# A change to a kernel

A Trainium2 kernel in Tile for eight cores. Each change is traced through the code before it is run; then its result is given, and at the end why.

## The inputs

From the reference program:

~~~python
kernel_name = 'mk_seq_postln_d2_jaxref_r8_a2d4ea'
~~~

The reference program's inputs, by name, type and shape, before any split over the cores:

~~~text
L0_attn_x: bfloat16 [8, 256, 256]
L0_attn_W_in: bfloat16 [1024, 256]
L0_attn_conv_w: bfloat16 [512, 1, 4]
L0_attn_conv_b: bfloat16 [512]
L0_attn_W_out: bfloat16 [256, 512]
L0_attn_W_mlp1: bfloat16 [1024, 256]
L0_attn_W_mlp2: bfloat16 [256, 1024]
L0_ffn_gate_w: bfloat16 [32, 256]
L0_ffn_Wg: bfloat16 [32, 256, 96]
L0_ffn_Wu: bfloat16 [32, 256, 96]
L0_ffn_Wd: bfloat16 [32, 96, 256]
L0_ffn_cWg: bfloat16 [16, 256, 128]
L0_ffn_cWu: bfloat16 [16, 256, 128]
L0_ffn_cWd: bfloat16 [16, 128, 256]
L1_attn_Wq: bfloat16 [256, 2048]
L1_attn_bq: bfloat16 [2048]
L1_attn_Wk: bfloat16 [256, 512]
L1_attn_bk: bfloat16 [512]
L1_attn_Wv: bfloat16 [256, 512]
L1_attn_bv: bfloat16 [512]
L1_attn_Wo: bfloat16 [2048, 256]
L1_attn_bo: bfloat16 [256]
L1_ffn_gate_weight: bfloat16 [16, 256]
L1_ffn_gate_up_weights: bfloat16 [16, 352, 256]
L1_ffn_down_weights: bfloat16 [16, 256, 176]
L1_ffn_shared_gate_up: bfloat16 [704, 256]
L1_ffn_shared_down: bfloat16 [256, 352]
~~~

## The kernel

This version passes the check below. Parts that the changes do not touch are left out, as marked.

~~~python
import contextlib
import concourse.bass as bass
import concourse.tile as tile
from concourse import mybir
F32 = mybir.dt.float32
F16 = mybir.dt.float16
BF16 = mybir.dt.bfloat16
ACT = mybir.ActivationFunctionType
ALU = mybir.AluOpType
AX = mybir.AxisListType
ENG = mybir.EngineType
PSUM = bass.MemoryType.PSUM
CHIP = [list(range(8))]
HALF = (slice(0, 128), slice(128, 256))
# ... lines 15 to 26 left out
class _K:
    def __init__(self, tc, ins, outs):
        self.tc, self.nc, self.ins, self.outs = tc, tc.nc, ins, outs
    def run(self):
        tc = self.tc
        with contextlib.ExitStack() as st:
            self.const = st.enter_context(tc.tile_pool(name="const", bufs=1))
            self.wt = st.enter_context(tc.tile_pool(name="wt", bufs=1))
# ... lines 35 to 41 stand in the diff
            self.loads()
            self.stage_a()
# ... lines 44 to 51 stand in the diff
        nc, ins, const, wt, act = self.nc, self.ins, self.const, self.wt, self.act
        nc.scalar.preload_act_table(ACT.Silu)
        x2 = const.tile([128, 2, 256], BF16, name="x")
        nc.sync.dma_start(out=x2[:], in_=ins["L0_attn_x"][0].rearrange("(t p) d -> p t d", t=2))
        self.x = [x2[:, t, :] for t in range(2)]
        wa = wt.tile([128, 7168], BF16, tag="wa", name="wa")
        self.w_in = wa[:, 0:2048].rearrange("p (k e) -> p k e", k=2)
        self.w_out = wa[:, 2048:3072].rearrange("p (k e) -> p k e", k=4)
        self.w_m1 = wa[:, 3072:5120].rearrange("p (k e) -> p k e", k=2)
        self.w_m2 = wa[:, 5120:7168].rearrange("p (k e) -> p k e", k=8)
        for q in range(2):
            nc.sync.dma_start_transpose(out=self.w_in[:, :, q * 512:(q + 1) * 512],
                                        in_=ins["L0_attn_W_in"][q * 512:(q + 1) * 512, :])
        nc.sync.dma_start_transpose(out=self.w_out, in_=ins["L0_attn_W_out"][:, :])
        nc.sync.dma_start_transpose(out=self.w_m1, in_=ins["L0_attn_W_mlp1"][:, :])
        nc.sync.dma_start_transpose(out=self.w_m2, in_=ins["L0_attn_W_mlp2"][:, :])
        self.idh = const.tile([128, 128], F16, name="idh")
        self.idb = const.tile([128, 128], BF16, name="idb")
        self.id2 = const.tile([128, 2, 128], F16, name="id2")
        self.mhalf = const.tile([128, 2], F32, name="mhalf")
        rows = const.tile([32, 128], BF16, name="rows")
# ... lines 73 to 79 stand in the diff
        for t in (self.idb, self.idh):
            nc.vector.memset(t[:], 1.0)
            nc.gpsimd.affine_select(out=t[:], in_=t[:], pattern=[[-1, 128]], compare_op=ALU.is_equal,
                                    fill=0.0, base=0, channel_multiplier=1)
        for t in range(2):
            nc.gpsimd.tensor_copy(self.id2[:, t, :], self.idh[:])
        nc.scalar.dma_start(out=cw16[:], in_=ins["L0_attn_conv_w"].rearrange("(j p) o c -> p j (o c)", p=128))
        nc.gpsimd.dma_start(out=rows[0:4, :], in_=ins["L0_attn_conv_b"].rearrange("(j p) -> j p", p=128))
        stg = act.tile([128, 10240], BF16, tag="cwb", name="stg")
        rawB = stg[:, 0:1536].rearrange("p (a c) -> p a c", a=4)
        self.mineB = [act.tile([128, n, 4, 128], BF16, name=f"mineB{q}") for q, n in enumerate((1, 2, 2))]
        for gu, nw in enumerate(("L0_ffn_Wg", "L0_ffn_Wu")):
            for k in range(2):
                nc.sync.dma_start(out=rawB[:, gu * 2 + k, :].rearrange("p (e i) -> p e i", e=4),
                                  in_=ins[nw][:, k * 128:(k + 1) * 128, :].rearrange("e p i -> p e i"))
        for gu, ns in enumerate(("L0_ffn_cWg", "L0_ffn_cWu")):
            for c in range(2):
                nc.sync.dma_start(out=self.mineB[2][:, c, gu * 2:gu * 2 + 2, :],
                                  in_=ins[ns][c].rearrange("(k p) i -> p k i", k=2))
        self.rawB, self.small = rawB, (rows, cw16, g0, g1)
    def loads_d(self):
        nc, ins, wt, act = self.nc, self.ins, self.wt, self.act
# ... lines 102 to 104 left out
        for dst, src in ((self.rawD, ins["L1_ffn_gate_up_weights"].rearrange("e r h -> (e r) h")),
                         (self.rawS, ins["L1_ffn_shared_gate_up"])):
            nc.sync.dma_start(out=dst[:, 0:5, :], in_=src[0:640, :].rearrange("(c p) h -> p c h", p=128))
            nc.sync.dma_start(out=dst[0:64, 5, :], in_=src[640:704, :])
        dn = self.dn = raw[0:32, 3072:6272]
        dsrc = ins["L1_ffn_down_weights"].rearrange("e h i -> h e i")
# ... lines 111 to 113 left out
        nc.sync.dma_start(out=dn[:, 2816:3168], in_=ins["L1_ffn_shared_down"][:, :])
# ... lines 115 to 137 left out
        ps = bank()
# ... lines 139 to 142 left out
    def diags(self, js, eng):
# ... lines 144 to 146 left out
        for j in js:
            for c in range(4):
                dst, w = self.diag[j // 2][:, j % 2, c, :], self.conv_w[:, j, c:c + 1]
# ... lines 150 to 153 left out
    def smalls1(self):
        nc, const = self.nc, self.const
        rows, cw16, g0, g1 = self.small
        ps = self.ptr.tile([128, 1024], BF16, tag="trp", name="trp")
        nc.tensor.transpose(ps[:, 0:32], rows[:], self.idb[0:32, 0:32])
        self.vecs = const.tile([128, 32], F32, name="vecs")
        nc.vector.tensor_copy(self.vecs[:], ps[:, 0:32])
    def smalls2(self):
        nc, const, ins = self.nc, self.const, self.ins
        rows, cw16, g0, g1 = self.small
        self.gw0 = const.tile([128, 2, 32], BF16, name="gw0")
        self.gw1 = const.tile([128, 2, 16], BF16, name="gw1")
        ps = self.ptr.tile([128, 1024], BF16, tag="trp", name="trp")
# ... lines 167 to 171 left out
        self.qscale = float(1.0 / (128.0 ** 0.5))
        self.bqs = const.tile([128, 16], F32, name="bqs")
        nc.vector.tensor_scalar(self.bqs[:], self.vecs[:, 4:20], self.qscale, None, op0=ALU.mult)
    def gather_b(self):
        nc, wt = self.nc, self.wt
        def pack(n, q):
            return lambda: nc.gpsimd.tensor_copy(self.mineB[n][:, q - n], self.rawB[:, :, q * 128:(q + 1) * 128])
        self.Bt = [wt.tile([128, 8, n, 4, 128], BF16, tag=f"b{q}", name=f"B{q}") for q, n in enumerate((1, 2, 2))]
        self.send(self.Bt, self.mineB, ["p n a i -> p (n a i)"] * 3, ["p r n a i -> p r (n a i)"] * 3, ["R p f -> S p R f"] * 3,
                  [(pack(0, 0),), (pack(1, 1), pack(1, 2)), ()])
    def gather_d(self):
# ... lines 183 to 186 left out
        self.send([self.D, self.Dr, self.wdT], [self.mineD, self.mineDr, self.mineWd],
                  ["p e k g i -> p (e k g i)", "p k g e i -> p (k g) (e i)", "p j h -> p (j h)"],
                  ["p r e a i -> p r (e a i)", "p a r i -> p a r i", "p r f -> p r f"],
                  ["R p f -> S p R f", "R p a i -> S p a R i", "R p f -> S p R f"], [()] * 3)
    def send(self, dst, src, spat, dpat, pats, prep):
        with self.tc.collective(replica_groups=CHIP, shared_outs=[d[:] for d in dst], sems=len(dst)) as cc:
            incs = []
            for sem, d, s, sp, dp, p, pre in zip(cc.sems, dst, src, spat, dpat, pats, prep):
                for f in pre:
                    f()
                incs.append(cc.remote_dma_broadcast_einops(d[:].rearrange(dp), s[:].rearrange(sp), remote_sem=sem, repeat=p))
            for sem, inc, d in zip(cc.sems, incs, dst):
                cc.wait_inc(sem, inc, acquire=[d[:]])
    def loads_b2(self):
        nc, ins, wt = self.nc, self.ins, self.wt
# ... lines 202 to 205 left out
        nc.sync.dma_start(out=self.wd[:], in_=ins["L0_ffn_Wd"].rearrange("e i h -> (e i) h").rearrange("(j p) h -> p j h", p=128))
        nc.sync.dma_start(out=self.cwd[:], in_=ins["L0_ffn_cWd"].rearrange("e p h -> p e h"))
    def loads_c(self):
        nc, ins, wt = self.nc, self.ins, self.wt
        self.wk = wt.tile([128, 2, 512], BF16, name="wk")
        self.wv = wt.tile([128, 2, 512], BF16, name="wv")
        self.wq = wt.tile([128, 2, 2048], BF16, name="wq")
        self.wo = wt.tile([128, 16, 256], BF16, name="wo")
        nc.sync.dma_start(out=self.bv[:], in_=ins["L1_attn_bv"].rearrange("(o d) -> o d", o=1).to_broadcast([128, 512]))
        for w, nm in ((self.wk, "Wk"), (self.wv, "Wv"), (self.wq, "Wq")):
            nc.sync.dma_start(out=w[:], in_=ins["L1_attn_" + nm].rearrange("(p k) c -> p k c", k=2))
        nc.sync.dma_start(out=self.wo[:], in_=ins["L1_attn_Wo"].rearrange("(h p) c -> p h c", p=128))
    def trans(self, src16, dst, t, inter=False, eng=None):
        nc = self.nc
        ps = self.ptr.tile([128, 2, 128], F16, tag="trp", name="trh")
        for k in range(2):
            s = src16.rearrange("t (p k) -> t k p", k=2)[:, k, :] if inter else src16[:, k * 128:(k + 1) * 128]
            nc.tensor.transpose(ps[:, k, :], s, self.idh[:])
        if eng is nc.scalar:
# ... lines 225 to 241 stand in the diff
        v = tmp.tile([128, 1], F32, name="rs_v")
# ... lines 243 to 269 stand in the diff
        ss = tmp.tile([128, 2], F32, name="ss")
        sq0, sq1 = (tmp.tile([128, 256], F32, tag="x2", name="sq") for _ in range(2))
        nc.vector.scalar_tensor_tensor(sq0[:], self.x[0], 1.0, self.x[0], op0=ALU.mult, op1=ALU.mult, accum_out=ss[:, 0:1])
        nc.scalar.activation(sq1[:], self.x[1], ACT.Square, accum_out=ss[:, 1:2])
        rows, cw16, g0, g1 = self.small
        ins = self.ins
        self.conv_w = self.const.tile([128, 4, 4], F32, name="conv_w")
        nc.vector.tensor_copy(self.conv_w[:], cw16[:])
        nc.scalar.dma_start(out=rows[20:24, :], in_=ins["L1_attn_bk"].rearrange("(j p) -> j p", p=128))
        v = tmp.tile([128, 2], F32, name="rx_v")
        nc.vector.tensor_scalar(v[:], ss[:], 1e-24, 1.0 / 256, op0=ALU.max, op1=ALU.mult)
        rx = tmp.tile([128, 2], F32, name="rx")
        nc.gpsimd.tensor_tensor(rx[:], v[:], self.mhalf[:], op=ALU.pow)
        hi = [tmp.tile([128, 256], F16, name="h_hi") for t in range(2)]
        lo = [tmp.tile([128, 256], F16, name="h_lo") for t in range(2)]
        for t in range(2):
            nc.vector.tensor_scalar(hi[t][:], self.x[t], rx[:, t:t + 1], None, op0=ALU.mult)
        for t in range(2):
            nc.vector.scalar_tensor_tensor(lo[t][:], self.x[t], rx[:, t:t + 1], hi[t][:], op0=ALU.mult, op1=ALU.subtract)
        self.diags((1,), nc.gpsimd)
        self.diags((3,), nc.scalar)
        for t in range(2):
            self.trans(hi[t][:], hT[0], t, eng=nc.scalar)
        self.diags((2,), nc.vector)
        nc.scalar.dma_start(out=rows[4:20, :], in_=ins["L1_attn_bq"].rearrange("(j p) -> j p", p=128))
        for t in range(2):
            self.trans(lo[t][:], hT[1], t)
        self.diags((0,), nc.vector)
        def proj(dst, e0):
            for p in range(2):
                for k in range(2):
                    self.mm(dst, self.w_in[:, k, e0:e0 + 128], hT[p][:, k, :], p + k == 0, p + k == 2)
        xp = {}
        xh = self.wt.tile([128, 2, 4, 260], F16, tag="wq", name="xh")
        nc.gpsimd.memset(xh[:, :, :, 0:4], 0.0)
        def split(b):
            for j in (2 * b, 2 * b + 1):
                nc.scalar.copy(xh[:, 0, j, 4:260], xp[b][:, j % 2, :])
                nc.vector.tensor_tensor(xh[:, 1, j, 4:260], xp[b][:, j % 2, :], xh[:, 0, j, 4:260], op=ALU.subtract)
        def conv(b):
            cv = self.mm4("cv")
            for j in (2 * b, 2 * b + 1):
                n = 0
                for p in range(2):
                    for c in range(4):
                        self.mm(cv[:, j % 2, :], self.diag[j // 2][:, j % 2, c, :], xh[:, p, j, c + 1:c + 257], n == 0, n == 7)
                        n += 1
            return cv
        szx = self.wt.tile([128, 2, 4, 256], F32, tag="wo", name="szx")
        sz, sx = szx[:, 0], szx[:, 1]
        yf = [act.tile([128, 256], F32, tag=f"oT{j}", name=f"yf{j}") for j in range(4)]
        ys = [act.tile([128, 2, 256], F16, tag=f"oT{4 + j}", name=f"ys{j}") for j in range(4)]
        def gate(b, cv, z):
            js = slice(2 * b, 2 * b + 2)
            nc.scalar.activation(sz[:, js, :], z[:], ACT.Silu)
            for j in (2 * b, 2 * b + 1):
                nc.scalar.activation(sx[:, j, :], cv[:, j % 2, :], ACT.Silu, bias=self.vecs[:, j:j + 1])
            for j in (2 * b, 2 * b + 1):
                nc.vector.tensor_tensor(ys[j][:, 0, :], sx[:, j, :], sz[:, j, :], op=ALU.mult)
                nc.vector.tensor_tensor(yf[j][:], sx[:, j, :], sz[:, j, :], op=ALU.mult)
                nc.vector.tensor_tensor(ys[j][:, 1, :], yf[j][:], ys[j][:, 0, :], op=ALU.subtract)
        for b in (1, 0):
            xp[b] = self.mm4("xp")
# ... lines 333 to 336 left out
        za = self.mm4("za")
        for q in range(2):
            proj(za[:, q, :], 512 + (2 + q) * 128)
        split(0)
        cva = conv(1)
        zb = self.mm4("zb")
        for q in range(2):
            proj(zb[:, q, :], 512 + q * 128)
        cvb = conv(0)
        gate(1, cva, za)
# ... lines 347 to 353 stand in the diff
        po = [self.pacc.tile([128, 256], F32, tag="acc_ps", name="po") for _ in range(2)]
        n = 0
        for j in (2, 3, 0, 1):
            for y in range(2):
                for t in range(2):
                    self.mm(po[t][:], ys[j][:, y, HALF[t]], self.w_out[:, j, :], n == 0, n == 7)
                n += 1
        x1 = [act.tile([128, 256], F32, tag=f"xB{t}", name=f"x1_{t}") for t in range(2)]
        xx1 = [act.tile([128, 256], F32, tag=f"V{t}", name=f"xx1_{t}") for t in range(2)]
        h2 = [tmp.tile([128, 256], F16, tag="h_hi", name="h2") for t in range(2)]
        for t in range(2):
            nc.vector.tensor_tensor(h2[t][:], po[t][:], self.x[t], op=ALU.add)
        for t in range(2):
            self.trans(h2[t][:], h2T, t, eng=(nc.vector, nc.scalar)[t])
        for t in range(2):
            nc.vector.tensor_tensor(x1[t][:], po[t][:], self.x[t], op=ALU.add)
        ss2 = tmp.tile([128, 2], F32, name="ss2")
        for t in range(2):
            nc.gpsimd.tensor_tensor(xx1[t][:], x1[t][:], self.x[t], op=ALU.add)
            sq = tmp.tile([128, 256], F32, tag="x2", name="sq")
            nc.scalar.activation(sq[:], x1[t][:], ACT.Square, accum_out=ss2[:, t:t + 1])
# ... lines 375 to 381 stand in the diff
                        self.mm(ps[:, q, :], self.w_m1[:, k, e0:e0 + 128], h2T[:, k, HALF[t]], k == 0, k == 1)
                if b:
                    nc.scalar.activation(rl[t][:, 4 * b:4 * b + 4, :], ps[:], ACT.Relu)
                else:
                    nc.vector.tensor_scalar(rl[t][:, 0:4, :], ps[:], 0.0, None, op0=ALU.max)
        v2 = tmp.tile([128, 2], F32, name="rx_v")
        nc.vector.tensor_scalar(v2[:], ss2[:], 1e-24, 1.0 / 256, op0=ALU.max, op1=ALU.mult)
# ... lines 389 to 406 stand in the diff
            n = 0
            for src in srcs:
                for k in range(2):
                    self.mm(lg[:, t, 0:E], src[:, k, HALF[t]], gw[:, k, :], n == 0, n == 2 * len(srcs) - 1)
                    n += 1
        return lg
    def route_1(self, lg, E):
        nc, tmp = self.nc, self.tmp
        m8 = tmp.tile([128, 2, 8], F32, name="m8")
        nb = tmp.tile([128, 2], F32, name="nb")
        for t in range(2):
            nc.vector.max(m8[:, t, :], lg[:, t, 0:E])
        nc.vector.tensor_scalar(nb[:], m8[:, :, 0], -0.5, None, op0=ALU.mult)
        th = tmp.tile([128, 2, E], F32, name="th")
# ... lines 421 to 431 stand in the diff
        if renorm:
            nc.vector.scalar_tensor_tensor(ex[:], th[:], 1.0, den[:], op0=ALU.add, op1=ALU.mult)
        for t in range(2):
            if not renorm:
                nc.vector.scalar_tensor_tensor(ex[:, t], th[:, t], 1.0, den[:, t], op0=ALU.add, op1=ALU.mult, accum_out=sm[:, t:t + 1])
            nc.vector.scalar_tensor_tensor(mk[:, t], lg[:, t, 0:E], m8[:, t, 3:4], ex[:, t], op0=ALU.is_ge, op1=ALU.mult,
                                           **(dict(accum_out=sm[:, t:t + 1]) if renorm else {}))
        rs = tmp.tile([128, 2], F32, name="rsum")
        nc.vector.reciprocal(rs[:], sm[:])
        return mk, rs
    def route_t(self, cwh, n, dst):
        nc = self.nc
        ps = self.ptr.tile([48, 256], F16, tag="trp", name="cwp")
        for t in range(2):
            nc.tensor.transpose(ps[0:n, HALF[t]], cwh[:, t, 0:n], self.idh[:])
        nc.vector.tensor_copy(dst, ps[0:n, :])
    def gu_alloc(self, jj):
        g, u = self.mm4("g"), self.mm4("u")
        return g, u
    def gu_mm(self, jj, w, gu, col, xT, ts):
        for i, dst in enumerate(gu):
            for q in range(w):
                for k in range(2):
                    self.mm(dst[:, q, ts], col(jj * 2 + q, i, k), xT[:, k, ts], k == 0, k == 1)
    def gu_act(self, jj, w, gu, name):
        nc = self.nc
        sg = self.tmp.tile([128, 2, 256], F16, tag="PT", name="sg", bufs=3)
        nc.scalar.activation(sg[:, 0:w], gu[0][:, 0:w], ACT.Silu)
        at = self.act.tile([128, 2, 256], F16, tag=f"a{jj}", name=f"{name}{jj}")
        nc.vector.tensor_tensor(at[:, 0:w], sg[:, 0:w], gu[1][:, 0:w], op=ALU.mult)
        return at
    def ffn(self, ntile, ncw, col, xT, name, route, cwb_of, first_mult, per):
        nc = self.nc
        npair = (ntile + 1) // 2
        a, done = [], 0
        ncp = (ncw + 1) // 2
        def mult(upto):
            nonlocal done
# ... lines 470 to 476 stand in the diff
        for t in range(2):
            self.gu_mm(0, 2, g0, col, xT, HALF[t])
            self.gu_mm(1, 2, g1, col, xT, HALF[t])
        for jj in range(npair):
            w = min(2, ntile - 2 * jj)
            if jj < 2:
                gu = (g0, g1)[jj]
            else:
                gu = self.gu_alloc(jj)
                self.gu_mm(jj, w, gu, col, xT, full)
            a.append(self.gu_act(jj, w, gu, name))
            if jj in route:
                route[jj]()
            if jj >= first_mult:
# ... lines 491 to 511 stand in the diff
            nc.vector.tensor_tensor(sp[:], pair[:, :, :, 0], pair[:, :, :, 1], op=ALU.add)
            for t in range(2):
                nc.vector.tensor_scalar(cwh[:, t, 0:32], mk[:, t], rs[:, t:t + 1], None, op0=ALU.mult)
                nc.vector.tensor_scalar(cwh[:, t, 32:48].rearrange("p (c r) -> p r c", c=2), sp[:, t].rearrange("p (r c) -> p r c", c=2),
                                        rs[:, t:t + 1], 0.05, op0=ALU.mult, op1=ALU.mult)
            S["cwh"] = cwh
        def r2():
            cwT = act.tile([48, 256], F16, name="cwT")
            self.route_t(S["cwh"], 48, cwT[:])
            cwd_ = self.dram.tile([48, 256], F16, name="cwdram")
            nc.sync.dma_start(out=cwd_[:], in_=cwT[:])
            cwb = act.tile([128, 40, 256], F16, tag="cwb", name="cwb")
            big = cwd_[0:32].rearrange("(m f) t -> f m t", f=4)
            dst = cwb[:, 0:24, :].rearrange("p (r m) t -> p r m t", r=3)
            for r, p0, p1, f in ((0, 0, 96, 0), (0, 96, 128, 1), (1, 0, 64, 1), (1, 64, 128, 2), (2, 0, 32, 2), (2, 32, 128, 3)):
                nc.sync.dma_start(out=dst[p0:p1, r], in_=big[f:f + 1].to_broadcast([p1 - p0, 8, 256]))
            nc.sync.dma_start(out=cwb[:, 24:40, :], in_=cwd_[32:48].rearrange("(o c) t -> o c t", o=1).to_broadcast([128, 16, 256]))
            S["cwb"] = cwb
            self.loads_c()
            self.loads_d()
        def col(j, gu, k):
            if j < 8:
# ... lines 534 to 579 stand in the diff
            self.mm(self.qps[p][:, q, ts], self.wq[:, k, h * 128:(h + 1) * 128], self.xBT[:, k, ts], k == 0, k == 1)
    def stage_c(self):
# ... lines 582 to 616 stand in the diff
            nc.vector.tensor_reduce(nm[:], Ss[h][:], axis=AX.X, op=ALU.max, negate=True)
            Ps[h] = tmp.tile([128, 2, 256], F16, name="P", bufs=5)
            sms[h] = tmp.tile([128, 2], F32, name="psm", bufs=5)
            for t in range(2):
                nc.scalar.activation(Ps[h][:, t, :], Ss[h][:, t, :], ACT.Exp, bias=nm[:, t:t + 1], accum_out=sms[h][:, t:t + 1])
        def st_R(h):
            rs = tmp.tile([128, 2], F32, name="prs", bufs=4)
            nc.vector.reciprocal(rs[:], sms[h][:])
            dg[h] = tmp.tile([128, 2, 128], F16, name="dg", bufs=4)
            nc.gpsimd.tensor_tensor(dg[h][:], self.id2[:], rs[:].rearrange("p (t o) -> p t o", o=1).to_broadcast([128, 2, 128]), op=ALU.mult)
        def st_T(h):
            pT = self.ptr.tile([128, 2, 256], F32, tag="trp", name="pTp")
            for t in range(2):
                for kt in range(2):
                    self.mm(pT[:, kt, HALF[t]], Ps[h][:, t, HALF[kt]], dg[h][:, t, :], True, True)
            PTs[h] = tmp.tile([128, 2, 256], F16, name="PT", bufs=3)
# ... lines 633 to 635 left out
                nc.vector.tensor_copy(PTs[h][:], pT[:])
        def st_V(h):
            kv = h // 4
            if h % 2 == 0:
                pos[h // 2] = self.pacc.tile([128, 2, 256], F32, tag="acc_ps", name="po")
            for kt in range(2):
                self.mm(pos[h // 2][:, h % 2, :], V[kt][:, kv * 128:(kv + 1) * 128], PTs[h][:, kt, :], kt == 0, kt == 1)
            if h % 2:
# ... lines 644 to 697 stand in the diff
        def r0():
# ... lines 699 to 705 stand in the diff
                                        rs[:, t:t + 1], None, op0=ALU.mult)
            S["cwh"] = cwh
        def r2():
            cwT = act.tile([16, 256], F16, name="cwT1")
            self.route_t(S["cwh"], 16, cwT[:])
            cwx = self.dram.tile([16, 256], F16, name="cwx")
            nc.sync.dma_start(out=cwx[:], in_=cwT[:])
            cwb = act.tile([128, 40, 256], F16, tag="cwb", name="cwb1")
            for e in range(2):
                nc.sync.dma_start(out=cwb[:, e * 8:e * 8 + 8, :],
                                  in_=cwx[e * 8:e * 8 + 8].rearrange("(o e) t -> o e t", o=1).to_broadcast([128, 8, 256]))
            rem = cwb[:, 16:22, :].rearrange("p (d m) t -> p m d t", d=2)
            src = cwx[:].rearrange("(e d r) t -> e r d t", e=2, d=2)
            n = 0
            for m in range(3):
                for e in range(8):
                    lo, hi = max(e * 48 - m * 128, 0), min(e * 48 + 48 - m * 128, 128)
                    if lo < hi:
                        n += 1
                        (nc.sync if n % 2 else nc.gpsimd).dma_start(out=rem[lo:hi, m], in_=src[e % 2, e // 2:e // 2 + 1].to_broadcast([hi - lo, 2, 256]))
            S["cwb"] = cwb
        def col(j, gu, k):
            if j < 16:
                return self.D[:, j % 8, j // 8, k * 2 + gu, :]
            if j < 22:
                return self.Dr[:, k * 2 + gu].rearrange("p r i -> p (r i)")[:, (j - 16) * 128:(j - 15) * 128]
            return self.shT[gu][:, k, (j - 22) * 128:(j - 21) * 128]
# ... lines 733 to 753 stand in the diff
~~~

## The check

Each version is built for the chip and then run in the instruction-level simulator with its race detector on. The run must end, and the outputs must be finite and agree with the reference within bounds. A version can fail by a data race, a semaphore race, a deadlock, NaN or inf, wrong values, a read of memory that it has not written, or a refusal by the build. The simulator fills memory that was never written with NaN and refuses most reads of bytes that still belong to an earlier tile. Tile gives a tile its slot at its first write; tiles of one tag take their slots in the order in which the code first writes them, while other ready work may be reordered; a deadlock over slots is found when the kernel is built.

## Change 1, to the kernel above

~~~diff
--- before.py
+++ after.py
@@ -35,7 +35,8 @@
             self.act = st.enter_context(tc.tile_pool(name="act", bufs=1))
             self.tmp = st.enter_context(tc.tile_pool(name="tmp", bufs=2))
             self.dram = st.enter_context(tc.tile_pool(name="dram", bufs=1, space=bass.MemoryType.DRAM))
-            self.pmm = st.enter_context(tc.tile_pool(name="pmm", bufs=4, space=PSUM))
+            self.pmm = st.enter_context(tc.tile_pool(name="pmm", bufs=1, space=PSUM))
+            self.nmm = 0
             self.pacc = st.enter_context(tc.tile_pool(name="pacc", bufs=2, space=PSUM))
             self.ptr = st.enter_context(tc.tile_pool(name="ptr", bufs=2, space=PSUM))
             st.enter_context(tc.manual_schedule(engines={ENG.PE, ENG.Activation, ENG.DVE, ENG.Pool, ENG.SP}))
@@ -44,8 +45,11 @@
             self.stage_b()
             self.stage_c()
             self.stage_d()
-    def mm4(self, name="mm"):
-        return self.pmm.tile([128, 2, 256], F32, tag="mm", name=name)
+    def mm4(self, name="mm", tag=None, shape=(128, 2, 256)):
+        if tag is None:
+            tag = "mx" if self.nmm % 4 == 3 else "mm"
+            self.nmm += 1
+        return self.pmm.tile(list(shape), F32, tag=tag, bufs=3 if tag == "mm" else 1, name=name)
     def mm(self, out, lhsT, rhs, start, stop):
         self.nc.tensor.matmul(out, lhsT, rhs, start=start, stop=stop)
     def loads(self):
@@ -73,7 +77,9 @@
         cw16 = const.tile([128, 4, 4], BF16, name="cw16")
         g0 = const.tile([32, 256], BF16, name="g0")
         g1 = const.tile([16, 256], BF16, name="g1")
-        self.bo = const.tile([128, 256], BF16, name="bo")
+        self.bo = const.tile([1, 256], BF16, name="bo")
+        self.ones = const.tile([1, 128], BF16, name="ones")
+        nc.vector.memset(self.ones[:], 1.0)
         self.bv = const.tile([128, 512], BF16, name="bv")
         nc.vector.memset(rows[:], 0.0)
         nc.vector.memset(self.mhalf[:], -0.5)
@@ -225,17 +231,11 @@
             nc.scalar.copy(dst[:, :, HALF[t]], ps[:])
         else:
             nc.vector.tensor_copy(dst[:, :, HALF[t]], ps[:])
-    def norm_add(self, ps, resid, scale=None):
-        nc, tmp = self.nc, self.tmp
-        x2 = tmp.tile([128, 256], F32, name="x2")
-        if scale is None:
-            nc.vector.tensor_tensor(x2[:], ps, resid[:], op=ALU.add)
-        else:
-            nc.vector.scalar_tensor_tensor(x2[:], ps, scale, resid[:], op0=ALU.mult, op1=ALU.add)
-        st = tmp.tile([128, 6], F32, name="bnst")
-        nc.vector.bn_stats(st[:], x2[:])
-        return x2, st
-    def norm_rs(self, x2, st):
+    def norm_sum(self, src):
+        st = self.tmp.tile([128, 6], F32, name="bnst")
+        self.nc.vector.bn_stats(st[:], src)
+        return self.norm_rs(src, st)
+    def norm_rs(self, src, st):
         nc, tmp = self.nc, self.tmp
         mv = tmp.tile([128, 2], F32, name="bnmv")
         nc.vector.bn_aggr(mv[:], st[:])
@@ -243,27 +243,36 @@
         nc.vector.tensor_scalar(v[:], mv[:, 1:2], 1e-5, None, op0=ALU.add)
         r = tmp.tile([128, 1], F32, name="rs_r")
         nc.gpsimd.tensor_tensor(r[:], v[:], self.mhalf[:, 0:1], op=ALU.pow)
-        return x2, mv, r
-    def norm_sum(self, ps, resid, scale=None):
-        return self.norm_rs(*self.norm_add(ps, resid, scale))
-    def norm2(self, ps, resid, scale, dst):
-        hi = [self.tmp.tile([128, 256], F16, tag="h_lo", name="sp_hi") for t in range(2)]
-        s0 = self.norm_sum(ps[0], resid[0], scale[0])
-        a1 = self.norm_add(ps[1], resid[1], scale[1])
+        return src, mv, r
+    def norm_hi(self, s, out):
+        src, mv, r = s
+        self.nc.vector.tensor_scalar(out, src, mv[:, 0:1], r[:], op0=ALU.subtract, op1=ALU.mult)
+    def norm_lo(self, s, hi, lo):
+        nc = self.nc
+        src, mv, r = s
+        nmr = self.tmp.tile([128, 1], F32, name="nmr")
+        nc.vector.tensor_scalar(nmr[:], mv[:, 0:1], r[:], -1.0, op0=ALU.mult, op1=ALU.mult)
+        full = self.tmp.tile([128, 256], F32, name="full")
+        nc.scalar.activation(full[:], src, ACT.Identity, scale=r[:], bias=nmr[:])
+        nc.gpsimd.tensor_tensor(lo, full[:], hi, op=ALU.subtract)
+    def norm2(self, srcs, hi, dst, pre=None):
+        pre = pre or (lambda t: None)
+        pre(0)
+        s0 = self.norm_sum(srcs[0])
+        pre(1)
+        st = self.tmp.tile([128, 6], F32, name="bnst")
+        self.nc.vector.bn_stats(st[:], srcs[1])
         self.norm_hi(s0, hi[0][:])
-        s1 = self.norm_rs(*a1)
+        s1 = self.norm_rs(srcs[1], st)
         self.trans(hi[0][:], dst, 0)
         self.norm_hi(s1, hi[1][:])
         self.trans(hi[1][:], dst, 1)
-        return [s0, s1], hi
-    def norm_hi(self, s, out):
-        x2, mv, r = s
-        self.nc.vector.tensor_scalar(out, x2[:], mv[:, 0:1], r[:], op0=ALU.subtract, op1=ALU.mult)
-    def norm_full(self, s, out):
-        x2, mv, r = s
-        nmr = self.tmp.tile([128, 1], F32, name="nmr")
-        self.nc.vector.tensor_scalar(nmr[:], mv[:, 0:1], r[:], -1.0, op0=ALU.mult, op1=ALU.mult)
-        self.nc.scalar.activation(out, x2[:], ACT.Identity, scale=r[:], bias=nmr[:])
+        return [s0, s1]
+    def res(self, nm):
+        return [[self.act.tile([128, 256], F16, tag=f"r{nm}{p}{t}", name=f"r{nm}{p}{t}") for t in range(2)] for p in "hl"]
+    def add_res(self, ps, rs, t, start=True):
+        for i, p in enumerate(rs):
+            self.mm(ps, self.idh[:], p[t][:], start and i == 0, False)
     def stage_a(self):
         nc, act, tmp = self.nc, self.act, self.tmp
         hT = [act.tile([128, 2, 256], F16, tag=f"a{16 + i}", name=f"hT{i}") for i in range(2)]
@@ -347,7 +356,7 @@
         gate(0, cvb, zb)
         nc.gpsimd.dma_start(out=g0[:], in_=ins["L0_ffn_gate_w"][:, :])
         nc.gpsimd.dma_start(out=g1[:], in_=ins["L1_ffn_gate_weight"][:, :])
-        nc.gpsimd.dma_start(out=self.bo[:], in_=ins["L1_attn_bo"].rearrange("(o d) -> o d", o=1).to_broadcast([128, 256]))
+        nc.gpsimd.dma_start(out=self.bo[:], in_=ins["L1_attn_bo"].rearrange("(o d) -> o d", o=1))
         self.gather_b()
         self.loads_b2()
         h2T = act.tile([128, 2, 256], F16, tag="xBT", name="h2T")
@@ -375,7 +384,7 @@
         rl = [(act, self.wt)[t].tile([128, 8, 128], F16, tag=("kT", "wv")[t], name=f"rl{t}") for t in range(2)]
         for t in range(2):
             for b in range(2):
-                ps = self.pmm.tile([128, 4, 128], F32, tag="mm", name="m1")
+                ps = self.mm4("m1", shape=(128, 4, 128))
                 for q in range(4):
                     e0 = (b * 4 + q) * 128
                     for k in range(2):
@@ -389,18 +398,19 @@
         r2 = tmp.tile([128, 2], F32, name="rx")
         nc.gpsimd.tensor_tensor(r2[:], v2[:], self.mhalf[:], op=ALU.pow)
         self.smalls2()
-        self.xA = [act.tile([128, 256], F32, name=f"xA{t}") for t in range(2)]
         self.xAT, self.xATl = (act.tile([128, 2, 256], F16, name=n) for n in ("xAT", "xATl"))
         pm = []
         for t in range(2):
             pm.append(self.pacc.tile([128, 256], F32, tag="acc_ps", name="pm"))
             for j in range(8):
                 self.mm(pm[t][:], rl[t][:, j, :], self.w_m2[:, j, :], j == 0, j == 7)
-        S, hi = self.norm2([p[:] for p in pm], xx1, [r2[:, t:t + 1] for t in range(2)], self.xAT)
-        self.lo = [tmp.tile([128, 256], F16, name=f"sp_lo{t}") for t in range(2)]
-        for t in range(2):
-            self.norm_full(S[t], self.xA[t][:])
-            nc.gpsimd.tensor_tensor(self.lo[t][:], self.xA[t][:], hi[t][:], op=ALU.subtract)
+        x2 = [tmp.tile([128, 256], F32, name="x2") for t in range(2)]
+        def pre(t):
+            nc.vector.scalar_tensor_tensor(x2[t][:], pm[t][:], r2[:, t:t + 1], xx1[t][:], op0=ALU.mult, op1=ALU.add)
+        self.rA = self.res("a")
+        S = self.norm2([x[:] for x in x2], self.rA[0], self.xAT, pre)
+        for t in range(2):
+            self.norm_lo(S[t], self.rA[0][t][:], self.rA[1][t][:])
     def route_logits(self, srcs, gw, E):
         lg = self.ptr.tile([128, 2, 32], F32, tag="trp", name="lg")
         for t in range(2):
@@ -421,11 +431,14 @@
         for t in range(2):
             nc.scalar.activation(th[:, t, :], lg[:, t, 0:E], ACT.Tanh, bias=nb[:, t:t + 1], scale=0.5)
         return m8, th
-    def route_2(self, lg, m8, th, E, renorm):
+    def route_2(self, th, E):
         nc, tmp = self.nc, self.tmp
         den = tmp.tile([128, 2, E], F32, name="den")
         nc.vector.tensor_scalar(den[:], th[:], -1.0, 1.0, op0=ALU.mult, op1=ALU.add)
         nc.vector.reciprocal(den[:], den[:])
+        return den
+    def route_3(self, lg, m8, th, den, E, renorm):
+        nc, tmp = self.nc, self.tmp
         ex = tmp.tile([128, 2, E], F32, name="ex")
         mk = tmp.tile([128, 2, E], F32, name="mk")
         sm = tmp.tile([128, 2], F32, name="sm")
@@ -470,7 +483,8 @@
             cwb = cwb_of()
             while done < min(upto, ncp):
                 w = min(2, ncw - 2 * done)
-                nc.vector.tensor_tensor(a[done][:, 0:w], a[done][:, 0:w], cwb[:, done * 2:done * 2 + w, :], op=ALU.mult)
+                eng = nc.gpsimd if done % 3 == 2 else nc.vector
+                eng.tensor_tensor(a[done][:, 0:w], a[done][:, 0:w], cwb[:, done * 2:done * 2 + w, :], op=ALU.mult)
                 done += 1
         full = slice(0, 256)
         g0, g1 = self.gu_alloc(0), self.gu_alloc(1)
@@ -491,21 +505,26 @@
                 mult(min(jj + 1, done + per))
         mult(npair)
         return a
-    def down(self, ntile, a, wcol, t):
+    def down(self, ntile, a, wcol, t, rs):
         ps = self.pacc.tile([128, 256], F32, tag="acc_ps", name="dn")
+        self.add_res(ps[:], rs, t)
         for j in range(ntile):
-            self.mm(ps[:], a[j // 2][:, j % 2, HALF[t]], wcol(j), j == 0, j == ntile - 1)
+            self.mm(ps[:], a[j // 2][:, j % 2, HALF[t]], wcol(j), False, j == ntile - 1)
         return ps
     def stage_b(self):
         nc, act, tmp = self.nc, self.act, self.tmp
         S = {}
         def r0():
             for t in range(2):
-                self.trans(self.lo[t][:], self.xATl, t, eng=nc.scalar)
+                self.trans(self.rA[1][t][:], self.xATl, t, eng=nc.scalar)
             S["lg"] = self.route_logits((self.xAT, self.xATl), self.gw0, 32)
             S["m8"], S["th"] = self.route_1(S["lg"], 32)
         def r1():
-            mk, rs = self.route_2(S["lg"], S["m8"], S["th"], 32, True)
+            S["den"] = self.route_2(S["th"], 32)
+        def r1b():
+            S["mk"] = self.route_3(S["lg"], S["m8"], S["th"], S["den"], 32, True)
+        def r1c():
+            mk, rs = S["mk"]
             cwh = tmp.tile([128, 2, 48], F16, name="cwh")
             sp = tmp.tile([128, 2, 16], F32, name="spair")
             pair = mk[:].rearrange("p t (c two) -> p t c two", two=2)
@@ -534,46 +553,81 @@
                 return self.Bt[0][:, j, 0, gu * 2 + k, :]
             i = j // 8 - 1
             return self.Bt[1 + i // 2][:, j % 8, i % 2, gu * 2 + k, :]
-        a = self.ffn(40, 40, col, self.xAT, "aB", {1: r0, 2: r1, 4: r2}, lambda: S["cwb"], 11, 2)
+        a = self.ffn(40, 40, col, self.xAT, "aB", {1: r0, 2: r1, 3: r1b, 4: r1c, 6: r2}, lambda: S["cwb"], 11, 2)
         nc.scalar.preload_act_table(ACT.Exp)
         self.xBT = act.tile([128, 2, 256], F16, name="xBT")
         wcol = lambda j: self.wd[:, 3 * (j % 8) + j // 8, :] if j < 24 else self.cwd[:, 2 * (j % 8) + (j - 24) // 8, :]
         ps = [self.pacc.tile([128, 256], F32, tag="acc_ps", name="dn") for t in range(2)]
         def down(t, j0, j1):
+            if j0 == 0:
+                self.add_res(ps[t][:], self.rA, t)
             for j in range(j0, j1):
-                self.mm(ps[t][:], a[j // 2][:, j % 2, HALF[t]], wcol(j), j == 0, j == 39)
+                self.mm(ps[t][:], a[j // 2][:, j % 2, HALF[t]], wcol(j), False, j == 39)
         down(0, 0, 40)
-        s0 = self.norm_sum(ps[0][:], self.xA[0])
-        hi = [tmp.tile([128, 256], F16, tag="h_lo", name="sp_hi") for t in range(2)]
-        xb = [act.tile([128, 256], F32, name=f"xB{t}") for t in range(2)]
+        s0 = self.norm_sum(ps[0][:])
+        self.rB = self.res("b")
         prep = self.prep_d()
         for j in range(0, 25, 5):
             down(1, j, j + 5)
             next(prep)
-        self.norm_hi(s0, hi[0][:])
-        self.trans(hi[0][:], self.xBT, 0, inter=True)
-        self.norm_full(s0, xb[0][:])
-        down(1, 25, 40)
+        self.norm_hi(s0, self.rB[0][0][:])
+        self.trans(self.rB[0][0][:], self.xBT, 0, inter=True)
+        self.norm_lo(s0, self.rB[0][0][:], self.rB[1][0][:])
+        down(1, 25, 31)
         self.c_pre(0)
-        s1 = self.norm_sum(ps[1][:], self.xA[1])
-        self.norm_hi(s1, hi[1][:])
-        self.trans(hi[1][:], self.xBT, 1, inter=True)
-        self.norm_full(s1, xb[1][:])
-        self.xB = xb
+        down(1, 31, 40)
+        self.s1 = s1 = self.norm_sum(ps[1][:])
+        self.norm_hi(s1, self.rB[0][1][:])
+        self.trans(self.rB[0][1][:], self.xBT, 1, inter=True)
         self.gather_d()
-        for xb in self.xB:
-            nc.gpsimd.tensor_tensor(xb[:], xb[:], self.bo[:], op=ALU.add)
     def c_pre(self, t):
+        nc, act = self.nc, self.act
         if t == 0:
-            self.kps = [self.mm4("kps") for _ in range(2)]
-            self.qps = {p: self.mm4("qps") for p in range(2)}
-        xT = self.xBT
+            self.kps = [self.mm4("kps", "mm"), self.mm4("kps", "mx")]
+            self.qps = {p: self.mm4("qps", "mm") for p in range(2)}
+            self.kT = act.tile([128, 4, 256], F16, name="kT")
+            self.qT = {p: act.tile([128, 2, 256], F16, tag=f"a{p}", name=f"qT{p}") for p in range(2)}
+            self.V = []
+        xT, ts = self.xBT, HALF[t]
+        dve, scl = nc.vector, nc.scalar
+        for q in range(2):
+            self.q_mm(0, q, ts)
+        self.q_evac(0, ts, (scl, scl) if t == 0 else (dve, scl))
         for v in range(4):
             for k in range(2):
-                self.mm(self.kps[v // 2][:, v % 2, HALF[t]], self.wk[:, k, v * 128:(v + 1) * 128], xT[:, k, HALF[t]], k == 0, k == 1)
-        for p in range(2):
-            for q in range(2):
-                self.q_mm(p, q, HALF[t])
+                self.mm(self.kps[v // 2][:, v % 2, ts], self.wk[:, k, v * 128:(v + 1) * 128], xT[:, k, ts], k == 0, k == 1)
+            if t == 0:
+                self.k_evac(v, ts, scl)
+        if t:
+            self.k_evac(0, ts, dve)
+            self.k_evac(1, ts, scl)
+        for q in range(2):
+            self.q_mm(1, q, ts)
+        if t == 0:
+            self.q_evac(1, ts, (scl, scl))
+            self.v_proj(0)
+    def q_evac(self, p, ts, engs):
+        nc = self.nc
+        for q in range(2):
+            h = 2 * p + q
+            if engs[q] is nc.scalar:
+                nc.scalar.activation(self.qT[p][:, q, ts], self.qps[p][:, q, ts], ACT.Identity, bias=self.bqs[:, h:h + 1], scale=self.qscale)
+            else:
+                nc.vector.tensor_scalar(self.qT[p][:, q, ts], self.qps[p][:, q, ts], self.qscale, self.bqs[:, h:h + 1], op0=ALU.mult, op1=ALU.add)
+    def k_evac(self, v, ts, eng):
+        nc = self.nc
+        dst, src, b = self.kT[:, v, ts], self.kps[v // 2][:, v % 2, ts], self.vecs[:, 20 + v:21 + v]
+        if eng is nc.scalar:
+            nc.scalar.activation(dst, src, ACT.Identity, bias=b)
+        else:
+            nc.vector.tensor_scalar(dst, src, b, None, op0=ALU.add)
+    def v_proj(self, t):
+        ps = self.pacc.tile([128, 512], F32, tag="acc_ps", name="mmv")
+        for k in range(2):
+            self.mm(ps[:], self.xBT[:, k, HALF[t]], self.wv[:, k, :], k == 0, k == 1)
+        vt = self.act.tile([128, 512], F16, name=f"V{t}")
+        self.nc.vector.tensor_tensor(vt[:], ps[:], self.bv[:], op=ALU.add)
+        self.V.append(vt)
     def q_mm(self, p, q, ts):
         h = 2 * p + q
         for k in range(2):
@@ -582,35 +636,11 @@
         nc, act, tmp = self.nc, self.act, self.tmp
         xT = self.xBT
         self.c_pre(1)
-        kT = act.tile([128, 4, 256], F16, name="kT")
-        qT = {}
-        def q_evac(p, both_act=False):
-            qT[p] = act.tile([128, 2, 256], F16, tag=f"a{p}", name=f"qT{p}")
-            for q in range(2):
-                h = 2 * p + q
-                if q or both_act:
-                    nc.scalar.activation(qT[p][:, q, :], self.qps[p][:, q, :], ACT.Identity, bias=self.bqs[:, h:h + 1], scale=self.qscale)
-                else:
-                    nc.vector.tensor_scalar(qT[p][:, q, :], self.qps[p][:, q, :], self.qscale, self.bqs[:, h:h + 1], op0=ALU.mult, op1=ALU.add)
-        def k_evac(v, eng):
-            if eng is nc.scalar:
-                nc.scalar.activation(kT[:, v, :], self.kps[v // 2][:, v % 2, :], ACT.Identity, bias=self.vecs[:, 20 + v:21 + v])
-            else:
-                nc.vector.tensor_scalar(kT[:, v, :], self.kps[v // 2][:, v % 2, :], self.vecs[:, 20 + v:21 + v], None, op0=ALU.add)
-        k_evac(0, nc.vector)
-        q_evac(0)
-        k_evac(1, nc.scalar)
-        V = []
-        def v_proj(t):
-            ps = self.pacc.tile([128, 512], F32, tag="acc_ps", name="mmv")
-            for k in range(2):
-                self.mm(ps[:], xT[:, k, HALF[t]], self.wv[:, k, :], k == 0, k == 1)
-            vt = act.tile([128, 512], F16, name=f"V{t}")
-            nc.vector.tensor_tensor(vt[:], ps[:], self.bv[:], op=ALU.add)
-            V.append(vt)
+        kT, qT, V = self.kT, self.qT, self.V
+        full = slice(0, 256)
         Ss, Ps, sms, dg, PTs, oT, pos = {}, {}, {}, {}, {}, [], {}
         def st_S(h):
-            Ss[h] = self.mm4("S")
+            Ss[h] = self.mm4("S", "mm")
             for t in range(2):
                 self.mm(Ss[h][:, t, :], qT[h // 2][:, h % 2, HALF[t]], kT[:, h // 4, :], True, True)
             nm = tmp.tile([128, 2], F32, name="nm", bufs=4)
@@ -644,54 +674,58 @@
                 o = act.tile([128, 2, 256], F16, tag=f"oT{h // 2}", name=f"oT{h // 2}")
                 nc.scalar.copy(o[:], pos[h // 2][:])
                 oT.append(o)
-        wo_ps = []
-        def st_W(t, h0, h1):
-            for h in range(h0, h1):
-                self.mm(wo_ps[t][:, 0, :], oT[h // 2][:, h % 2, HALF[t]], self.wo[:, h, :], h == 0, h == 15)
-        LT, LV = 3, 4
+        self.rC = self.res("c")
+        wo = []
+        def st_W(p, ts=(0, 1)):
+            if not wo:
+                wo.append(self.mm4("wo_ps", "mx"))
+                for t in range(2):
+                    self.add_res(wo[0][:, t, :], self.rB, t, t == 0)
+                    self.mm(wo[0][:, t, :], self.ones[:], self.bo[:], False, False)
+            for t in ts:
+                for h in (2 * p, 2 * p + 1):
+                    self.mm(wo[0][:, t, :], oT[p][:, h % 2, HALF[t]], self.wo[:, h, :], False, t == 1 and h == 15)
+        LT, LV, LW = 3, 4, 6
         for i in range(16):
             st_S(i)
             if i == 0:
-                k_evac(2, nc.scalar)
-                k_evac(3, nc.vector)
-                v_proj(0)
-            if i == 1:
-                q_evac(1)
-                v_proj(1)
+                self.q_evac(1, HALF[1], (nc.vector, nc.scalar))
+                self.v_proj(1)
+                self.k_evac(2, HALF[1], nc.scalar)
+                self.k_evac(3, HALF[1], nc.scalar)
+            if i == 2:
+                self.norm_lo(self.s1, self.rB[0][1][:], self.rB[1][1][:])
             if i % 2 == 0 and 2 <= i // 2 + 2 <= 7:
                 p = i // 2 + 2
-                self.qps[p] = self.mm4("qps")
+                qT[p] = act.tile([128, 2, 256], F16, tag=f"a{p}", name=f"qT{p}")
+                self.qps[p] = self.mm4("qps", "mm")
                 for q in range(2):
-                    self.q_mm(p, q, slice(0, 256))
-                q_evac(p)
+                    self.q_mm(p, q, full)
+                self.q_evac(p, full, (nc.vector, nc.scalar))
             if i >= 1:
                 st_R(i - 1)
             if i >= LT:
                 st_T(i - LT)
             if i >= LV:
                 st_V(i - LV)
+            if i >= LW + 1 and (i - LW) % 2:
+                st_W((i - LW) // 2)
         st_R(15)
-        wo_ps = [self.mm4("wo_ps") for _ in range(2)]
         nc.scalar.preload_act_table(ACT.Silu)
         st_T(13)
-        st_W(0, 0, 10)
         st_V(12)
         st_T(14)
-        st_W(1, 0, 10)
         st_V(13)
+        st_W(5)
         st_T(15)
-        st_W(0, 10, 12)
-        st_W(1, 10, 12)
         st_V(14)
         st_V(15)
-        st_W(0, 12, 16)
-        self.xC, self.xCT = [], act.tile([128, 2, 256], F16, tag="mineB0", name="xCT")
-        st_W(1, 12, 16)
-        N, hi = self.norm2([p[:, 0, :] for p in wo_ps], self.xB, [None, None], self.xCT)
-        for t in range(2):
-            xc = act.tile([128, 256], F32, tag=f"mineB{t + 1}", name=f"xC{t}")
-            self.norm_full(N[t], xc[:])
-            self.xC.append(xc)
+        st_W(6)
+        self.xCT = act.tile([128, 2, 256], F16, tag="mineB0", name="xCT")
+        st_W(7)
+        N = self.norm2([wo[0][:, t, :] for t in range(2)], self.rC[0], self.xCT)
+        for t in range(2):
+            self.norm_lo(N[t], self.rC[0][t][:], self.rC[1][t][:])
     def stage_d(self):
         nc, act, tmp = self.nc, self.act, self.tmp
         S = {}
@@ -699,7 +733,10 @@
             S["lg"] = self.route_logits((self.xCT,), self.gw1, 16)
             S["m8"], S["th"] = self.route_1(S["lg"], 16)
         def r1():
-            mk, rs = self.route_2(S["lg"], S["m8"], S["th"], 16, False)
+            S["den"] = self.route_2(S["th"], 16)
+            S["mk"] = self.route_3(S["lg"], S["m8"], S["th"], S["den"], 16, False)
+        def r1b():
+            mk, rs = S["mk"]
             cwh = tmp.tile([128, 2, 48], F16, name="cwh")
             for t in range(2):
                 nc.vector.tensor_scalar(cwh[:, t, 0:16].rearrange("p (e r) -> p r e", e=2), mk[:, t].rearrange("p (r e) -> p r e", e=2),
@@ -733,21 +770,23 @@
         def wcol(j):
             i = 2 * (j % 8) + j // 8 if j < 16 else j
             return self.wdT[:, :, i * 32:(i + 1) * 32]
-        a = self.ffn(25, 22, col, self.xCT, "aD", {0: r0, 1: r1, 3: r2}, lambda: S["cwb"], 9, 2)
+        a = self.ffn(25, 22, col, self.xCT, "aD", {0: r0, 1: r1, 2: r1b, 3: r2}, lambda: S["cwb"], 9, 2)
         fin = [act.tile([128, 256], BF16, tag=f"a{18 + t}", name=f"fin{t}") for t in range(2)]
         both = self.wt.tile([128, 2, 8, 256], BF16, tag="wa", name="every")
         every = [both[:, t] for t in range(2)]
         out = self.outs[0].rearrange("r (t p) d -> t p r d", p=128)
-        with self.tc.collective(replica_groups=CHIP, shared_outs=[both[:]], sems=2) as cc:
-            ps = [self.down(25, a, wcol, t) for t in range(2)]
+        pieces = ((0, 0, 128), (1, 0, 64), (1, 64, 128))
+        with self.tc.collective(replica_groups=CHIP, shared_outs=[both[:]], sems=3) as cc:
+            ps = [self.down(25, a, wcol, t, self.rC) for t in range(2)]
             incs = []
-            for t in range(2):
-                s = self.norm_sum(ps[t][:], self.xC[t])
-                self.norm_hi(s, fin[t][:])
-                incs.append(cc.remote_dma_broadcast_einops(every[t], fin[t][:], remote_sem=cc.sems[t], repeat="R p f -> S p R f"))
-            for t in range(2):
-                cc.wait_inc(cc.sems[t], incs[t], acquire=[every[t]])
-            for t in range(2):
-                nc.sync.dma_start(out=out[t], in_=every[t])
+            for i, (t, p0, p1) in enumerate(pieces):
+                if p0 == 0:
+                    s = self.norm_sum(ps[t][:])
+                    self.norm_hi(s, fin[t][:])
+                incs.append(cc.remote_dma_broadcast_einops(every[t][p0:p1], fin[t][p0:p1, :], remote_sem=cc.sems[i], repeat="R p f -> S p R f"))
+            for i, (t, p0, p1) in enumerate(pieces):
+                cc.wait_inc(cc.sems[i], incs[i], acquire=[every[t][p0:p1]])
+            for t, p0, p1 in pieces:
+                nc.sync.dma_start(out=out[t, p0:p1], in_=every[t][p0:p1])
 def kernel(tc: tile.TileContext, ins: dict, outs: list) -> None:
     _K(tc, ins, outs).run()
~~~

### Trace

1. Hunks in order.
 - `pmm` goes to `bufs=1`. `mm4` picks tag "mm" (`bufs=3`) or "mx" (one slot) by `nmm % 4`.
 - `bo` shrinks to [1,256], and `ones` [1,128] is new.
 - `norm_add` and `norm_full` go; `norm_sum`, `norm_lo`, `norm2(srcs, hi, dst, pre)`, `res` and `add_res` come.
 - Stage A builds `rA` in place of `xA` and `lo`; m1 goes through `mm4`.
 - `route_2` is split into `route_2` and `route_3`.
 - `mult` sends every third product to gpsimd.
 - `down` and stage_b start with `add_res`.
 - `c_pre` now also evacuates q and k and runs `v_proj(0)`.
 - Stage C takes `wo` in one "mx" bank and runs `st_W` inside the loop.
 - Stage D splits its routing and sends three pieces on three semaphores.

2. PSUM budget. pmm has 3 + 1 banks, `pacc` 2, `ptr` 2: eight, the bank count per partition. m1 is [128,4,128] F32 = 2048 bytes, one bank.

3. Does the new tag rotation wait on a tile that the code frees later? Calls 0,1,2 get mm, call 3 mx, calls 4,5,6 mm, call 7 mx. Call 4 needs call 0's slot, call 5 call 1's, call 7 call 3's. These calls take the slot of the call four earlier if the tiles are freed in call order, as with four equal slots. Stage A: in the order xp1, xp0, za, cva, zb, cvb, zb needs xp1 and cvb needs xp0. `split(0)` stands before conv(1) and cvb; the call that splits xp1 lies in left-out lines. In the ffn, g0,u0,g1,u1 are four consecutive calls, and call five comes after `gu_act(0)`. Any starting phase gives three mm and one mx, so nothing sticks. `bank()` is defined in a left-out line, so its tag is not checked.

4. Explicit tags in C. `c_pre(0)` takes kps0, qps0, qps1 on the three mm slots and kps1 on mx. `c_pre(1)` ends the reads of qps0 (`q_evac(0, ...)`) and kps0 (`k_evac(0)`, `k_evac(1)`). So S0 at i=0 finds a slot, and qps2 takes the other. qps1 is freed by `q_evac(1, HALF[1], ...)` at i=0, so S1 finds one. Later trips have one S and at most one qps, each read in its own trip. mx: kps1 is last read by `k_evac(2)` and `k_evac(3)` at i=0; `wo` is first written at i=7. No cycle.

5. `pacc`. In stage_b ps[0] and ps[1] fill it. `v_proj(0)` in `c_pre(0)` needs a slot while ps[1] is half accumulated. ps[0]'s last read is the Identity activation in `norm_lo(s0, ...)`, issued before `c_pre(0)`; it waits only on PE work already issued. `v_proj(1)` at i=0 reuses the first mmv slot. pos[0] at i=4 takes mmv1's. pos[1] at i=6 needs ps[1], whose last read is `norm_lo(self.s1, ...)` at i==2. It closes.

6. Accumulation bits. `down` opens with `add_res`: the hi matmul has start True, lo has False, and the weights pass False, so everything adds. In `wo` both halves sit in one bank: t=0 starts, which per the Trainium skill's PSUM page clears the bits of the whole 2 KiB bank in the written quadrants. t=1 then begins with False on clear bits, so it overwrites, and lo, bo and the heads add. Had t=1 also started, t=0's sum would be lost; `t == 0` as the start argument prevents that. Nobody else starts in mx until stage D, whose first mx call must wait for the `norm_lo(N[t])` reads.

7. Does the missing stop on t=0 matter? Only `t == 1 and h == 15` stops. The same skill page says that last_mm has no observable effect on hardware, and the reads in `norm2` come after the final matmul of the bank.

8. The head order of `st_W`. i=7 gives p=0, 9→1, 11→2, 13→3, 15→4. `st_V(i-4)` has run through 3 at i=7, so oT[0] exists; at i=15 it has run through 11, so oT[4] exists. The tail: V13 before W5 needs oT[5], present since V11; W6 and W7 follow V15, which appends oT[7]. All 16 heads are added once per t.

9. kT and qT coverage. `c_pre(0)` fills HALF0 of all four v, and of qT0 and qT1. `c_pre(1)` fills HALF1 of kT 0 and 1 and of qT0. i=0 fills kT 2 and 3 and qT1. S2 (qT1) comes at i=2, S8 (kT 2) at i=8. qT2 is made at i=0, used at i=4; the last, qT7, at i=10, used at 14. V holds both tiles by i=0, through the same list object, before `st_V(0)` at i=4. Nothing unwritten is read.

10. Early reuse of act tags. qT0 and qT1 take a0 and a1 while `down(1, 31, 40)` is still to come. Those matmuls read a[15] to a[19]; a[0] and a[1] end with `down(1, 0, 5)`. kT follows rl0, V0 follows xx1_0, both dead since stage A. wv and bv come from `loads_c`, called in `r2` at jj=6.

11. Residuals. `res` returns [[h0,h1],[l0,l1]], and `add_res` uses `p[t]` for hi, then lo, through the identity: idh.T @ p = p, in natural column order. rA lo is written by gpsimd from `full` and hi, all SBUF, so GpSimd's lack of PSUM access is respected; `full` comes from ScalarE, which may read PSUM. rB[1][1] is written at i==2 and read at i=7. rC lo is written before `down` in D. bo: ones [1,128] by bo [1,256], K=1, adds bo to each token; both are written in stage A. hi + lo F16 keeps the residual well below BF16 output error.

12. tmp lifetimes. s1's bnmv, rs_r stay live until i==2, with no other norm between. The two x2 tiles live to `norm_lo` with `bufs=2`, and later code shown asks for no more x2.

13. Routing. lg stays in one trp slot from jj=1 to route_3 at jj=3; the printed ffn takes no trp in between. `r1c` unpacks `S["mk"]`, and `r2` at jj=6 precedes first_mult 11. In D, r1b at 2 precedes r2 at 3. In `mult`, gpsimd's operands `a` and `cwb` are SBUF F16 tiles, and the next reader is PE through a tracked tile.

14. Last collective. Pieces (0,0:128), (1,0:64), (1,64:128) cover both tiles exactly; each has its own semaphore, its own returned inc and a matching acquire. The output stores use the same slices, and partition starts are 0 or 64. Sharing one semaphore would have let pieces fill each other's count; `cc.sems[i]` excludes it.

15. Space. Added: rA, rB, rC 6144 bytes, `full` 2048, `ones` 256. Removed: xA 2048, sp_lo 2048. Net +4352 bytes per partition. Tiles in left-out lines keep the total from being formed.

16. Weighing. No fault was reached. The riskiest new access is the shared `wo` bank, where t=1 relies on t=0's start; `self.add_res(wo[0][:, t, :], self.rB, t, t == 0)` settles it. What remains open is the space total and the unseen `bank()`. The forecast is a pass.

Verdict before the run: it passes the check (chance of passing: 77 in 100).

### Result

The version passed the check.

## Why change 1 passed

A near version deadlocked:

~~~text
concourse.bass_interp.DeadlockException: Deadlock detected!
Tile full_511 (needed by I-512, InstActivation from kernel.py::256) is waiting for a slot of tag 'x2' of pool 'tmp' (bufs=2); all of that tag's slots are held by x2_475, x2_476.
If the tiles on a line above must be live at the same time, raise bufs= for their tag or give some of them another tag.
Core 0, ins I-513, InstTensorTensor from kernel.py::257 deadlocked waiting for instruction I-512, InstActivation from kernel.py::256 to complete in instruction I-513
Core 0, ins I-517, InstActivation from kernel.py::256 deadlocked waiting for instruction I-512, InstActivation from kernel.py::256 to start in instruction I-517
[cut]
~~~

From that version to this one:

~~~diff
--- before.py
+++ after.py
@@ -253,5 +253,5 @@
         nmr = self.tmp.tile([128, 1], F32, name="nmr")
         nc.vector.tensor_scalar(nmr[:], mv[:, 0:1], r[:], -1.0, op0=ALU.mult, op1=ALU.mult)
-        full = self.tmp.tile([128, 256], F32, tag="x2", name="full")
+        full = self.tmp.tile([128, 256], F32, name="full")
         nc.scalar.activation(full[:], src, ACT.Identity, scale=r[:], bias=nmr[:])
         nc.gpsimd.tensor_tensor(lo, full[:], hi, op=ALU.subtract)
@@ -271,7 +271,7 @@
     def res(self, nm):
         return [[self.act.tile([128, 256], F16, tag=f"r{nm}{p}{t}", name=f"r{nm}{p}{t}") for t in range(2)] for p in "hl"]
-    def add_res(self, ps, rs, t):
+    def add_res(self, ps, rs, t, start=True):
         for i, p in enumerate(rs):
-            self.mm(ps, self.idh[:], p[t][:], i == 0, False)
+            self.mm(ps, self.idh[:], p[t][:], start and i == 0, False)
     def stage_a(self):
         nc, act, tmp = self.nc, self.act, self.tmp
@@ -681,9 +681,9 @@
                 wo.append(self.mm4("wo_ps", "mx"))
                 for t in range(2):
-                    self.add_res(wo[0][:, t, :], self.rB, t)
+                    self.add_res(wo[0][:, t, :], self.rB, t, t == 0)
                     self.mm(wo[0][:, t, :], self.ones[:], self.bo[:], False, False)
             for t in ts:
                 for h in (2 * p, 2 * p + 1):
-                    self.mm(wo[0][:, t, :], oT[p][:, h % 2, HALF[t]], self.wo[:, h, :], False, h == 15)
+                    self.mm(wo[0][:, t, :], oT[p][:, h % 2, HALF[t]], self.wo[:, h, :], False, t == 1 and h == 15)
         LT, LV, LW = 3, 4, 6
         for i in range(16):
~~~

The tightest spot is the end of stage A. `x2 = [tmp.tile([128, 256], F32, name="x2") for t in range(2)]` takes both slots of tag "x2" (`tmp` has `bufs=2`). Both tiles stay live until their `norm_lo`, because the activation there reads `src`, which is `x2[t]`.

The passing line is `full = self.tmp.tile([128, 256], F32, name="full")`. Its default tag is its own name, so `full` draws on two slots of its own and the activation can start. The other lines that differ set start and stop flags of matmuls and take no slot.

The near version gave `full` the tag "x2". Its message says `full_511`, needed by I-512, waits for a slot of "x2" while x2_475 and x2_476 hold both. These are the two stage A tiles: no other printed code of that version gives a tile of `tmp` the name `x2`. I-512 reads the first tile and is its last reader, so the slot would be released only after I-512, which itself waits for it. The second tile is released only after the later activation, I-517 on the same line 256, which waits for I-512 to start. I-513, the gpsimd subtract on line 257, waits for I-512 to complete.

The deciding rule is Tile's: tiles of one tag share its `bufs` slots, and a slot frees after all accessors of its tile. The deadlock gives no program, so nothing reaches a chip.

The trace in hindsight. The forecast was right, but its reasons only half met the real risk. Step 12 saw that "The two x2 tiles live to `norm_lo` with `bufs=2`", but did not ask under which tag `full`, written in that same activation, is placed. Step 15 counted `full` as 2048 added bytes, which already treats it as a tag of its own. Step 16 named the `wo` bank as the riskiest access instead.

Step 11 is false in "both are written in stage A": `ones` is set by `nc.vector.memset(self.ones[:], 1.0)` in `loads`; only `bo` is loaded in `stage_a`.

The pass settles the open space total and the unseen `bank()` for this build. Step 3 rested on left-out lines for the split of xp1.

To carry over. When a change moves a helper's scratch tile or lengthens the life of its source, check the scratch tile's tag: if source tiles hold every slot of that tag until the instruction that writes the scratch, it can never start.
